# A change to a kernel

A Trainium2 kernel in raw Bass. Each change is traced through the code before it is run; then its result is given, and at the end why.

## The inputs

From the reference program:

~~~python
kernel_name = 'mk_dlrm_tower_d1_rec_r8_5eaf27'
~~~

The reference program's inputs, by name, type and shape:

~~~text
r_dense_x: float32 [2048, 128]
ids: int32 [2048, 26]
tbl_0: float32 [125000, 128]
tbl_1: float32 [1000, 128]
tbl_2: float32 [1000, 128]
tbl_3: float32 [12500, 128]
tbl_4: float32 [12500, 128]
tbl_5: float32 [1000, 128]
tbl_6: float32 [1250, 128]
tbl_7: float32 [1000, 128]
tbl_8: float32 [1000, 128]
tbl_9: float32 [1250, 128]
tbl_10: float32 [1000, 128]
tbl_11: float32 [1000, 128]
tbl_12: float32 [12500, 128]
tbl_13: float32 [12500, 128]
tbl_14: float32 [1250, 128]
tbl_15: float32 [1250, 128]
tbl_16: float32 [1000, 128]
tbl_17: float32 [1250, 128]
tbl_18: float32 [12500, 128]
tbl_19: float32 [12500, 128]
tbl_20: float32 [1000, 128]
tbl_21: float32 [1250, 128]
tbl_22: float32 [1250, 128]
tbl_23: float32 [1250, 128]
tbl_24: float32 [1250, 128]
tbl_25: float32 [12500, 128]
W_top1: float32 [479, 512]
b_top1: float32 [512]
W_top2: float32 [512, 256]
b_top2: float32 [256]
W_top3: float32 [256, 1]
~~~

## The kernel

This version passes the check below. Parts that the changes do not touch are left out, as marked.

~~~python
import concourse.bass as bass
from concourse import mybir
from contextlib import ExitStack
def dlrm_tower(nc, dense, ids, tables, w1, b1, w2, b2, w3, out):
    fp32, f32r = mybir.dt.float32, mybir.dt.float32r
    fp16, i32 = mybir.dt.float16, mybir.dt.int32
    ALU = mybir.AluOpType
    ACT = mybir.ActivationFunctionType
    P = 128
    B, D = dense.shape
    NF = len(tables)
    F = NF + 1
    FP = 32
    TILES = B // P
    SUPER = TILES // 2
    SB = 2 * P
    N1, N2 = w1.shape[1], w2.shape[1]
    PAIRS = F * (F - 1) // 2
    ZC = 3
    ZB = 3
    ZN = [F - 1 - i for i in range(0, F - 1, ZB)]
    ZAT = [ZB * sum(ZN[:b]) for b in range(len(ZN))]
    ZK = ZB * sum(ZN) // ZC
    assert ZK * ZC == ZB * sum(ZN) and ZK <= P
    QUADS = P // 4
    LOOKUPS = [[1, 2], [7, 8], [10, 11], [5, 16]]
    ONEHOT = [f for group in LOOKUPS for f in group]
    GROUPS = [[0, 3, 6, 9], [12, 13, 14, 15], [17, 18, 19], [20, 21, 22, 23], [4], [24, 25, NF]]
    SLOTS = [f for group in GROUPS for f in group]
    GATHERED = [f for f in SLOTS if f != NF]
    PARTS = [[0, 1, 2], [3], [4, 5]]
    IN_PART = [sum(f != NF for g in part for f in GROUPS[g]) for part in PARTS]
    DENSE_SLOT = SLOTS.index(NF)
    NG, NO = len(GATHERED), len(ONEHOT)
    ROWS = tables[ONEHOT[0]].shape[0]
    CH = 8
    RP = ROWS // CH
    RS = RP // 16 * 16
    NL = len(LOOKUPS)
    AT = [sum(len(x) for x in LOOKUPS[:g]) for g in range(NL)]
    HOTS = 3
    RING = 3
    assert (SUPER - 2) % RING == 0
    def slot(phase, t):
        return (2 * phase + t) % RING
    def first_tile(phase):
        return 0 if slot(phase, 0) < slot(phase, 1) else 1
    W1Z_RUNS = []
    row = 0
    for i in range(F - 1):
        at, left = ZAT[i // ZB] + i % ZB * ZN[i // ZB], F - 1 - i
        while left:
            n = min(left, ZK - at % ZK)
            W1Z_RUNS.append((at // ZK, at % ZK, row, n))
            at, row, left = at + n, row + n, left - n
    GP = 8
    QG = QUADS // GP
    assert QG * 4 * F <= 512
    assert sorted(ONEHOT + SLOTS) == list(range(F)) and all(tables[f].shape[0] == ROWS for f in ONEHOT)
    ROWT = [[("rows", t, g) for g in range(len(GROUPS))] for t in range(2)]
    PER = 2 * len(GROUPS)
    assert PER % 2 == 0
    def fill_of(s, name):
        n = name[1] if name[0] == "ids" else NL + len(GROUPS) * name[1] + name[2]
        return n % 2, s * (PER // 2) + n // 2 + 1
    ctx = ExitStack()
    with ctx:
        def sb(name, shape, dt):
            return ctx.enter_context(nc.sbuf_tensor(name, shape, dt))
        def pb(name, shape, dt):
            return ctx.enter_context(nc.psum_tensor(name, shape, dt))
        def sem(name):
            return ctx.enter_context(nc.semaphore(name))
# ... lines 74 to 84 left out
        slots_flat = [features[:, i].rearrange("p c f -> p (c f)") for i in range(RING)]
        ids_raw = slots_flat[0][:, 0:TILES * NF].bitcast(i32).rearrange("p (t f) -> p t f", t=TILES)
        ids_half = slots_flat[0][:, TILES * NF:TILES * NF + SB // 2].bitcast(fp16).rearrange("p (t k) -> p t k", t=2)[:, :, 0:SUPER * NO]
        denseT = sb("denseT", [P, RING, SB], fp32)
        gram_sb = sb("gram_sb", [P, 2, F, QUADS], fp32)
        grams, gramsT = gram_sb[:, 0], gram_sb[:, 1]
# ... lines 91 to 93 left out
        h1 = sb("h1", [P, N1 // P, SB], fp32)
        h2 = sb("h2", [P, 2, N2], fp32)
# ... lines 96 to 98 left out
        def place(flat, n):
            return flat[0:RP, n * CH * D:(n + 1) * CH * D].rearrange("p (k d) -> p k d", k=CH)
        rows1 = rows[:, 1].rearrange("p g d -> p (g d)")
        ROWS_PLACES, SLOT_PLACES = 2, P * FP // (CH * D)
# ... lines 103 to 107 left out
        w1z_hi = sb("w1z_hi", [ZK, ZC, N1], f32r)
        w1z_lo = sb("w1z_lo", [ZK, ZC, N1], f32r)
        w1d = sb("w1d", [P, N1], fp32)
        w2_sb = sb("w2_sb", [P, N1 // P, N2], fp32)
        w3_rows = sb("w3_rows", [P, N2], fp32)
        b1_sb = sb("b1_sb", [P, N1 // P], fp32)
        b2_rows = sb("b2_rows", [P, N2], fp32)
        ids_dram = nc.dram_tensor("ids_dram", (SUPER * NO, SB), fp16, kind="Internal").ap()
        fillp = [pb(f"fillp{i}", [P, 512], fp32) for i in range(2)]
        lookp = [pb(f"lookp{i}", [P, 512], fp32) for i in range(2)]
        gramp = [pb(f"gramp{i}", [P, 512], fp32) for i in range(2)]
        mlpp = pb("mlpp", [P, 2, 512], fp32)
        idsp = mlpp[0:SUPER * NO, 0, 0:P].bitcast(fp16)
        zp = [mlpp[0:ZK, 1, 0:ZC * P], gramp[1][0:ZK, 0:ZC * P]]
        ids_loaded = sem("ids_loaded")
        gather_ids_loaded = sem("gather_ids_loaded")
        table_loaded = [sem(f"table_loaded{k}") for k in range(NO)]
        w1z_loaded = sem("w1z_loaded")
        w1z_zeroed = sem("w1z_zeroed")
        weights_loaded = sem("weights_loaded")
        rows_gathered = [[sem(f"rows_gathered{i}_{part}") for part in range(len(PARTS))] for i in range(2)]
# ... lines 129 to 142 left out
        z_filled = sem("z_filled")
        zT_hi_ready = sem("zT_hi_ready")
        zT_lo_ready = sem("zT_lo_ready")
# ... lines 146 to 153 left out
        gram_filled = sem("gram_filled")
        gram_drained = sem("gram_drained")
        gram_turned = sem("gram_turned")
# ... lines 157 to 159 left out
        h2_filled = sem("h2_filled")
        h2_ready = sem("h2_ready")
        ids_stored = sem("ids_stored")
        ids_spread = sem("ids_spread")
        ids_shifted = sem("ids_shifted")
        y_ready = sem("y_ready")
        block = ctx.enter_context(nc.Block())
        def wait_filled(eng, s, name):
            bank, count = fill_of(s, name)
            eng.wait_ge(bank_filled[bank], count)
            return bank
        def wait_drained(eng, s, name):
            bank, count = fill_of(s, name)
            eng.wait_ge(bank_drained[bank], count)
        ID_RUNS = []
        for phase in range(RING):
# ... lines 176 to 180 left out
        def run_of(fs):
            return slice(fs[0], fs[-1] + 1, fs[1] - fs[0] if len(fs) > 1 else 1)
        dense_v = dense.rearrange("(p t) d -> p t d", t=TILES)
        @block.sync
        def _(sp):
            ids_v = ids.rearrange("(p t) f -> p t f", t=TILES)
            sp.dma_start(gather_ids[:, :, :], ids_v).then_inc(gather_ids_loaded, 16)
            for at, tiles in ID_RUNS:
                sp.dma_start(ids_raw[:, at, :], ids_v[:, tiles, :]).then_inc(ids_loaded, 16)
            def load_dense(t, tile):
                sp.dma_start(rows[:, t, DENSE_SLOT, :], dense_v[:, tile, :]).then_inc(dense_loaded[t], 16)
            for k, f in enumerate(ONEHOT):
                rows_v = tables[f].rearrange("(p k) d -> p k d", k=CH)
                sp.dma_start(table_raw[k][0:RS], rows_v[0:RS]).then_inc(table_loaded[k], 16)
                sp.dma_start(table_raw[k][RS:RP], rows_v[RS:RP]).then_inc(table_loaded[k], 16)
                if k < 2:
                    load_dense(k, k)
            sp.dma_start(w1d[:, :], w1[PAIRS:PAIRS + D, :]).then_inc(weights_loaded, 16)
            sp.dma_start(w2_sb[:, :, :], w2.rearrange("(c p) n -> p c n", p=P)).then_inc(weights_loaded, 16)
            sp.dma_start(w3_rows[:, :], bass.AP(w3.tensor, w3.offset, [[0, P], [1, N2]])).then_inc(weights_loaded, 16)
            sp.dma_start(b1_sb[:, :], b1.rearrange("(c p) -> p c", p=P),
                         allow_slow_non_contiguous=True).then_inc(weights_loaded, 16)
            sp.dma_start(b2_rows[:, :], bass.AP(b2.tensor, b2.offset, [[0, P], [1, N2]])).then_inc(weights_loaded, 16)
            sp.wait_ge(ids_ready, 1)
            sp.dma_start(ids_dram, ids_rows[0:SUPER * NO, :]).then_inc(ids_stored, 16)
            sp.wait_ge(ids_stored, 16)
            def spread_ids(u):
                sp.wait_ge(onehot_built, u * NO)
                row = ids_dram[bass.ds(u * NO, NO), :]
                sp.dma_start(ids_all[0:RP].rearrange("p g j c -> p (g j) c"),
                             bass.AP(row.tensor, row.offset, [[0, RP], [SB, NO], [1, SB]])).then_inc(ids_spread, 16)
            spread_ids(1)
            sp.wait_ge(w1z_zeroed, 2)
            for c, at, row, n in W1Z_RUNS:
                sp.dma_start(w1z_raw[c][at:at + n, :], w1[row:row + n, :]).then_inc(w1z_loaded, 16)
            for s in range(1, SUPER):
                for t in range(2):
                    wait_drained(sp, s - 1, ROWT[t][-1])
                    load_dense(t, bass.ds(s * 2 + t, 1))
                    if t == 0 and s < SUPER - 1:
                        spread_ids(s + 1)
            sp.wait_ge(y_ready, SUPER)
            sp.dma_start(out.rearrange("(p t) o -> p (t o)", t=TILES), y[:, :]).then_inc(out_stored, 16)
            sp.wait_ge(out_stored, 16)
        WEIGHTS = 5 * 16
        @block.gpsimd
        def _(pool):
            pool.memset(ids_rows[:, :].bitcast(fp32), 0.0).then_inc(ids_rows_zeroed, 1)
            pool.wait_ge(zeroed, 1)
            pool.affine_select(out=ident[:, :], in_=ident[:, :], compare_op=ALU.not_equal, fill=1.0,
                               base=0, pattern=[[-1, P]], channel_multiplier=1).then_inc(ident_made, 1)
            pool.iota(minus_row[:, :], [[0, 1]], base=0, channel_multiplier=-CH,
                      allow_small_or_imprecise_dtypes=True).then_inc(rows_numbered, 1)
            pool.wait_ge(gather_ids_loaded, 16)
            def gather(t, s):
                pool.sem_inc(gather_begun, 1)
                for part, groups in enumerate(PARTS):
                    for f in [f for g in groups for f in GROUPS[g] if f != NF]:
                        pool.indirect_dma_start(
                            rows[:, t, SLOTS.index(f), :], None, tables[f],
                            bass.IndirectOffsetOnAxis(ap=gather_ids[:, s * 2 + t, f:f + 1], axis=0)).then_inc(rows_gathered[t][part], 16)
            gather(0, 0)
            pool.wait_ge(lo_ready, ROWS_PLACES)
            gather(1, 0)
            for s in range(1, SUPER):
                for t in range(2):
                    wait_drained(pool, s - 1, ROWT[t][-1])
                    gather(t, s)
        @block.tensor
        def _(pe):
            def open_fill(s, name):
                bank, count = fill_of(s, name)
                if not isinstance(count, int) or count > 1:
                    pe.wait_ge(bank_drained[bank], count - 1)
                return bank
            def ids_fill(it, s, g):
                bank = open_fill(it, ("ids", g))
                for j in range(len(LOOKUPS[g])):
                    row = ident16[:, bass.ds(s * NO + AT[g] + j, 1)].to_broadcast([P, P])
                    last = pe.matmul(fillp[bank][:, j * SB:(j + 1) * SB], row, ids_rows[:, :], start=True, stop=True)
                last.then_inc(bank_filled[bank], 1)
            def lookup_part(s, k, n):
                g = max(x for x in range(NL) if AT[x] <= k)
                j = k - AT[g]
                half, c0 = n // 2, n % 2 * (CH // 2)
                first = isinstance(s, int) and s == 0
                if n == 0:
                    pe.wait_ge(onehot_half, s * NO + k + 1)
                    if first:
                        pe.wait_ge(hi_ready, k + 1)
                    if j == 0 and not (first and g < 2):
                        pe.wait_ge(lookup_drained, s * NL + g - 1)
                elif n == 1:
                    pe.wait_ge(onehot_built, s * NO + k + 1)
                elif n == 2 and first:
                    pe.wait_ge(lo_ready, k + 1)
                table = (table_hi, table_lo)[half]
                for c in range(c0, c0 + CH // 2):
                    last = pe.matmul(lookp[g % 2][:, j * SB:(j + 1) * SB], table[:, k, c, :], onehot[:, k % HOTS, c, :],
                                     start=(half == 0 and c == 0), stop=(half == 1 and c == CH - 1))
                if n == 3:
                    last.then_inc(looked_up, 1)
            def lookup(s, g):
                for j in range(len(LOOKUPS[g])):
                    for n in range(4):
                        lookup_part(s, AT[g] + j, n)
            def rows_fill(s, t, g):
                bank = open_fill(s, ("rows", t, g))
                part = [g in groups for groups in PARTS].index(True)
                if g == PARTS[part][0]:
                    pe.wait_ge(rows_gathered[t][part], (s + 1) * (16 * IN_PART[part]))
                if g == len(GROUPS) - 1:
                    pe.wait_ge(dense_loaded[t], (s + 1) * 16)
                slot = sum(len(x) for x in GROUPS[:g])
                for j in range(len(GROUPS[g])):
                    last = pe.transpose(fillp[bank][:, j * D:(j + 1) * D], rows[:, t, slot + j, :], ident[:, :])
                last.then_inc(bank_filled[bank], 1)
            def z_fill(s, t):
                pe.wait_ge(z_packed, s * 2 + t + 1)
                for c in range(ZC):
                    last = pe.transpose(zp[t][:, c * P:(c + 1) * P], z[:, t, c * ZK:(c + 1) * ZK], ident[:, :])
                last.then_inc(z_filled, 1)
            def features_ready(s, t):
                for name in ROWT[t][-2:]:
                    wait_drained(pe, s, name)
                pe.wait_ge(lookup_drained, s * NL + NL)
            def gram(s, phase, t, groups):
                for g in groups:
                    if g >= 2:
                        pe.wait_ge(gram_drained, (s * 2 + t) * GP + g - 1)
                    elif g == 0 and not (isinstance(s, int) and s == 0 and t == 0):
                        pe.wait_ge(gram_drained, (s * 2 + t) * GP)
                    for q in range(QG):
                        at = 4 * (g * QG + q)
                        quad = features[:, slot(phase, t), at:at + 4, :]
                        last = pe.matmul(gramp[g % 2][:, q * 4 * F:(q + 1) * 4 * F],
                                         quad.rearrange("d j f -> d (j f)"), quad[:, :, 0:F], start=True, stop=True)
                    last.then_inc(gram_filled, 1)
            def units(n):
                return mlpp[:, n // 2, n % 2 * SB:(n % 2 + 1) * SB]
            def layer1_dense(phase, half):
                for n in (2 * half, 2 * half + 1):
                    pe.matmul(units(n), w1d[:, n * P:(n + 1) * P], denseT[:, phase, :],
                              start=(n % 2 == 0), stop=False, skip_group_check=True)
            def layer1(n):
                for c in range(ZC):
                    for w, zT in ((w1z_hi, zT_hi), (w1z_hi, zT_lo), (w1z_lo, zT_hi)):
                        last = pe.matmul(units(n), w[:, c, n * P:(n + 1) * P], zT[:, c, :],
                                         start=False, stop=(c == ZC - 1 and w is w1z_lo), skip_group_check=True)
                if n % 2 == 1:
                    last.then_inc(h1_filled, 1)
            def layer2(u, t, half):
                for c in (2 * half, 2 * half + 1):
                    if t == 0 and c % 2 == 0:
                        pe.wait_ge(h1_ready, u * 2 + c // 2 + 1)
                    last = pe.matmul(mlpp[:, 0, t * N2:(t + 1) * N2], h1[:, c, t * P:(t + 1) * P], w2_sb[:, c, :],
                                     start=(c == 0), stop=(c == N1 // P - 1))
                if t == 1 and half == 1:
                    last.then_inc(h2_filled, 1)
            def next_layer1(u):
                pe.wait_ge(h2_ready, u + 1)
            def gram_beside_lookups(s, phase, t):
                parts = [(k, n) for k in range(t * NO // 2, (t + 1) * NO // 2) for n in range(4)]
                gram(s, phase, t, (0,))
                for g in range(1, GP):
                    gram(s, phase, t, (g,))
                    for k, n in parts[2 * (g - 1):2 * g if g < GP - 1 else len(parts)]:
                        lookup_part(s + 1, k, n)
            def superblock(s, phase):
                mlp = not (isinstance(s, int) and s == 0)
                ahead = not (isinstance(s, int) and s == SUPER - 1)
                if mlp:
                    before = (phase - 1) % RING
                    rows_fill(s, 0, 0)
                    rows_fill(s, 0, 1)
                    layer1_dense(before, 0)
                    rows_fill(s, 0, 2)
                    z_fill(s - 1, 1)
                for g in (3, 4, 5):
                    rows_fill(s, 0, g)
                if mlp:
                    pe.wait_ge(zT_lo_ready, s * 2)
                    layer1_dense(before, 1)
                    for n in range(N1 // P):
                        layer1(n)
                features_ready(s, 0)
                if not ahead:
                    gram(s, phase, 0, (0, 1))
                    layer2(s - 1, 0, 0)
                    gram(s, phase, 0, (2, 3))
                    layer2(s - 1, 0, 1)
                    gram(s, phase, 0, (4, 5))
                    layer2(s - 1, 1, 0)
                    gram(s, phase, 0, (6, 7))
                    for g in range(4):
                        rows_fill(s, 1, g)
                    layer2(s - 1, 1, 1)
                    z_fill(s, 0)
                    rows_fill(s, 1, 4)
                    rows_fill(s, 1, 5)
                    next_layer1(s - 1)
                    features_ready(s, 1)
                    gram(s, phase, 1, (0, 1, 2))
                    layer1_dense(phase, 0)
                    gram(s, phase, 1, (3, 4))
                    pe.wait_ge(zT_lo_ready, s * 2 + 1)
                    layer1_dense(phase, 1)
                    gram(s, phase, 1, (5, 6, 7))
                    z_fill(s, 1)
                    pe.wait_ge(zT_lo_ready, s * 2 + 2)
                    for n in range(N1 // P):
                        layer1(n)
                    for t in range(2):
                        for half in range(2):
                            layer2(s, t, half)
                    return
                gram_beside_lookups(s, phase, 0)
                rows_fill(s, 1, 0)
                rows_fill(s, 1, 1)
                if mlp:
                    layer2(s - 1, 0, 0)
                rows_fill(s, 1, 2)
                if mlp:
# ... lines 404 to 430 left out
            pe.wait_ge(pads_zeroed, 2)
            superblock(0, 0)
            pe.wait_ge(pads_zeroed, RING)
            pe.wait_ge(w1z_hi_ready, 1)
            pe.wait_ge(w1z_lo_ready, 1)
            pe.wait_ge(weights_loaded, WEIGHTS)
            with pe.Fori(0, (SUPER - 2) // RING) as i:
                for n in range(1, RING + 1):
                    superblock(i * RING + n, n % RING)
            superblock(SUPER - 1, (SUPER - 1) % RING)
        @block.scalar
        def _(act):
            def copy(o, i):
                return act.activation(o, i, ACT.Copy)
            def drain_rows(s, phase, t, g):
                bank = wait_filled(act, s, ("rows", t, g))
                dst = features[:, slot(phase, t)].rearrange("d (q j) f -> d f j q", j=4)
                src = fillp[bank][:, :].rearrange("d (f j q) -> d f j q", j=4, q=QUADS)
                fs = GROUPS[g]
                def copy_rows(fs):
                    if run_of(fs).step > 1 or len(fs) == 1:
                        return copy(dst[:, run_of(fs)], src[:, 0:len(fs)])
                    return copy(dst.rearrange("d f j q -> d j q f")[:, :, :, run_of(fs)],
                                src[:, 0:len(fs)].rearrange("d f j q -> d j q f"))
                if NF in fs:
                    copy_rows(fs)
                    at = fs.index(NF) * P
                    last = copy(denseT[:, phase, t * P:(t + 1) * P], fillp[bank][:, at:at + P])
                else:
                    last = copy_rows(fs)
                last.then_inc(bank_drained[bank], 1)
            def drain_gram(s, t, g):
                act.wait_ge(gram_filled, s * (2 * GP) + GP * t + g + 1)
                for j in range(4):
                    src = gramp[g % 2][32 * j:32 * j + 32, 0:QG * 4 * F].rearrange("f (q c) -> f c q", q=QG)
                    last = copy(grams[32 * j:32 * j + 32, :, g * QG:(g + 1) * QG], src[:, j * F:(j + 1) * F])
                last.then_inc(gram_drained, 1)
            def drain_ids(it, g):
                bank = wait_filled(act, it, ("ids", g))
                n = len(LOOKUPS[g]) * SB
                act.activation(ids_all[:, g].rearrange("p j c -> p (j c)")[:, 0:n], fillp[bank][:, 0:n], ACT.Identity,
                               bias=minus_row[:, :]).then_inc(bank_drained[bank], 1)
            def drain_lookup(s, phase, g):
                act.wait_ge(looked_up, s * NO + AT[g] + len(LOOKUPS[g]))
                a, b = sorted((slot(phase, 0), slot(phase, 1)))
                dst = features[:, a:b + 1:b - a][:, :, :, run_of(LOOKUPS[g])]
                n = len(LOOKUPS[g])
                copy(dst, lookp[g % 2][:, 0:n * SB].rearrange("d (f t c) -> d t c f", f=n, t=2)).then_inc(lookup_drained, 1)
            def high_z(s, t):
                act.wait_ge(z_filled, s * 2 + t + 1)
                copy(zT_hi[:, :, t * P:(t + 1) * P],
                     zp[t].rearrange("k (c n) -> k c n", c=ZC)).then_inc(zT_hi_ready, 1)
            def relu1(u, half):
                act.wait_ge(h1_filled, u * 2 + half + 1)
                for n in (2 * half, 2 * half + 1):
                    last = act.activation(h1[:, n, :], mlpp[:, half, n % 2 * SB:(n % 2 + 1) * SB],
                                          ACT.Relu, bias=b1_sb[:, n:n + 1])
                last.then_inc(h1_ready, 1)
            def high_w1z():
                act.wait_ge(w1z_loaded, 16 * len(W1Z_RUNS))
                for c in range(ZC):
                    last = copy(w1z_hi[:, c], w1z_raw[c])
                last.then_inc(w1z_hi_ready, 1)
            def drain_grams(s, t, groups):
                if groups[0] == 0 and not (isinstance(s, int) and s == 0 and t == 0):
                    act.wait_ge(gram_turned, s * 2 + t)
                for g in groups:
                    drain_gram(s, t, g)
            def superblock(s, phase):
                mlp = not (isinstance(s, int) and s == 0)
                ahead = not (isinstance(s, int) and s == SUPER - 1)
                after = (phase + 1) % RING
                if mlp:
                    for g in range(3):
                        drain_rows(s, phase, 0, g)
                    high_z(s - 1, 1)
                for g in (3, 4, 5):
                    drain_rows(s, phase, 0, g)
                if mlp:
                    relu1(s - 1, 0)
                    relu1(s - 1, 1)
                drain_grams(s, 0, range(GP))
                if ahead:
                    drain_lookup(s + 1, after, 0)
                    drain_lookup(s + 1, after, 1)
                if not mlp:
                    high_w1z()
                for g in range(4):
                    drain_rows(s, phase, 1, g)
                if not ahead:
                    high_z(s, 0)
                drain_rows(s, phase, 1, 4)
                drain_rows(s, phase, 1, 5)
                if ahead:
                    high_z(s, 0)
                    drain_grams(s, 1, range(0, 6))
                    drain_lookup(s + 1, after, 2)
                    drain_grams(s, 1, range(6, GP))
                    drain_lookup(s + 1, after, 3)
                else:
                    drain_grams(s, 1, range(GP))
            act.wait_ge(rows_numbered, 1)
            act.wait_ge(ids_transposed, 1)
            act.wait_ge(ids_rows_zeroed, 1)
            copy(ids_rows[0:SUPER * NO, :].rearrange("k (t q j) -> k t j q", j=4, q=QUADS),
                 idsp.rearrange("k (t j q) -> k t j q", j=4, q=QUADS)).then_inc(ids_ready, 1)
            for k in range(NO):
                if k in AT:
                    drain_ids(0, AT.index(k))
                act.wait_ge(table_loaded[k], 32)
                copy(table_hi[:, k], table_raw[k]).then_inc(hi_ready, 1)
                if k in (3, 5):
                    drain_lookup(0, 0, k // 2 - 1)
            drain_lookup(0, 0, NL - 2)
            for g in range(3):
                drain_rows(0, 0, 0, g)
            drain_lookup(0, 0, NL - 1)
            act.wait_ge(lo_ready, NO)
            superblock(0, 0)
            act.wait_ge(w1z_lo_ready, 1)
            with act.Fori(0, (SUPER - 2) // RING) as i:
                for n in range(1, RING + 1):
                    superblock(i * RING + n, n % RING)
            superblock(SUPER - 1, (SUPER - 1) % RING)
            high_z(SUPER - 1, 1)
            relu1(SUPER - 1, 0)
            relu1(SUPER - 1, 1)
        @block.vector
        def _(dve):
            def build(s, k):
                g = max(x for x in range(NL) if AT[x] <= k)
                j = k - AT[g]
                if isinstance(s, int) and s == 0:
                    if j == 0:
                        wait_drained(dve, 0, ("ids", g))
                elif k == 0:
                    dve.wait_ge(ids_spread, s * 16)
                    numbers = ids_all[0:RP].rearrange("p g j c -> p (g j c)")
                    dve.tensor_scalar(numbers, numbers, minus_row[0:RP, :], None, ALU.add).then_inc(ids_shifted, 1)
                    dve.wait_ge(ids_shifted, s)
                if k >= HOTS:
                    dve.wait_ge(looked_up, s * NO + k - HOTS + 1)
                elif k == 0 and not (isinstance(s, int) and s == 0):
                    dve.wait_ge(looked_up, s * NO)
                for c in range(CH):
                    last = dve.tensor_scalar(onehot[:, k % HOTS, c, :], ids_all[0:RP, g, j, :],
                                             float(c), None, ALU.is_equal)
                    if c == CH // 2 - 1:
                        last.then_inc(onehot_half, 1)
                        dve.wait_ge(onehot_half, s * NO + k + 1)
                last.then_inc(onehot_built, 1)
                dve.wait_ge(onehot_built, s * NO + k + 1)
            def pack(s, t):
                dve.wait_ge(gram_drained, (s * 2 + t + 1) * GP)
                if not (isinstance(s, int) and s == 0 and t == 0):
                    dve.wait_ge(z_packed, s * 2 + t)
                dve.transpose(gramsT[:, :, :].rearrange("p g f -> p (g f)"),
                              grams[:, :, :].rearrange("p g q -> p (g q)")).then_inc(gram_turned, 1)
                dve.wait_ge(gram_turned, s * 2 + t + 1)
                if not (isinstance(s, int) and s == 0):
                    dve.wait_ge(z_filled, s * 2 + t - 1)
                flat = gramsT[:, :, :].rearrange("p g f -> p (g f)")
                for b, n in enumerate(ZN):
                    at = ZB * b * FP + ZB * b + 1
                    rows_b = bass.AP(flat.tensor, flat.offset + at, [flat.ap[0], [FP + 1, ZB], [1, n]])
                    last = dve.tensor_copy(z[:, t, ZAT[b]:ZAT[b] + ZB * n].rearrange("p (r n) -> p r n", r=ZB), rows_b)
                last.then_inc(z_packed, 1)
            def low_z(s, t):
                dve.wait_ge(zT_hi_ready, s * 2 + t + 1)
                dve.tensor_tensor(zT_lo[:, :, t * P:(t + 1) * P], zp[t].rearrange("k (c n) -> k c n", c=ZC),
                                  zT_hi[:, :, t * P:(t + 1) * P], ALU.subtract).then_inc(zT_lo_ready, 1)
            def layer3(u):
                dve.wait_ge(h2_filled, u + 1)
                bias = bass.AP(b2_rows[:, :].tensor, b2_rows[:, :].offset, [b2_rows[:, :].ap[0], [0, 2], [1, N2]])
                dve.tensor_tensor(h2[:, :, :], mlpp[:, 0, :].rearrange("p (t n) -> p t n", t=2), bias,
                                  ALU.add).then_inc(h2_ready, 1)
                dve.wait_ge(h2_ready, u + 1)
                for t in range(2):
                    last = dve.scalar_tensor_tensor(h2[:, t, :], h2[:, t, :], 0.0, w3_rows[:, :], ALU.max, ALU.mult,
                                                    accum_out=y[:, bass.ds(u * 2 + t, 1)])
                last.then_inc(y_ready, 1)
            def low_w1z():
                dve.wait_ge(w1z_hi_ready, 1)
                for c in range(ZC):
                    last = dve.tensor_tensor(w1z_lo[:, c], w1z_raw[c], w1z_hi[:, c], ALU.subtract)
                last.then_inc(w1z_lo_ready, 1)
            def superblock(s):
                mlp = not (isinstance(s, int) and s == 0)
                ahead = not (isinstance(s, int) and s == SUPER - 1)
                if mlp:
                    low_z(s - 1, 1)
                if ahead:
                    for k in range(6):
                        build(s + 1, k)
                pack(s, 0)
                if not mlp:
                    low_w1z()
                low_z(s, 0)
                if mlp:
                    layer3(s - 1)
                if ahead:
                    build(s + 1, 6)
                    build(s + 1, 7)
                pack(s, 1)
            dve.memset(ident[:, :], 0.0).then_inc(zeroed, 1)
            dve.wait_ge(ident_made, 1)
            dve.tensor_copy(ident16[:, :], ident[:, :]).then_inc(ident16_made, 1)
            dve.wait_ge(ident16_made, 1)
            dve.wait_ge(ids_loaded, 16 * len(ID_RUNS))
# ... lines 640 to 642 left out
            def split(k):
                dve.wait_ge(hi_ready, k + 1)
                dve.tensor_tensor(table_lo[:, k], table_raw[k], table_hi[:, k], ALU.subtract).then_inc(lo_ready, 1)
            dve.wait_ge(ids_transposed, 1)
            for i in (0, 1):
                dve.memset(features[:, i, :, F:FP], 0.0).then_inc(pads_zeroed, 1)
            for k in range(NO):
                split(k)
                build(0, k)
            dve.wait_ge(lo_ready, NO)
            dve.memset(features[:, 2, :, F:FP], 0.0).then_inc(pads_zeroed, 1)
            dve.memset(h1[:, :, :], 0.0).then_inc(w1z_zeroed, 1)
            dve.memset(h2[:, :, :], 0.0).then_inc(w1z_zeroed, 1)
            superblock(0)
            with dve.Fori(0, (SUPER - 2) // RING) as i:
                for n in range(1, RING + 1):
                    superblock(i * RING + n)
            superblock(SUPER - 1)
            low_z(SUPER - 1, 1)
            layer3(SUPER - 1)
_TABLES = [f"tbl_{i}" for i in range(26)]
_INS = ["r_dense_x", "ids"] + _TABLES + ["W_top1", "b_top1", "W_top2", "b_top2", "W_top3"]
def kernel(**inputs):
    import numpy as _np
    import concourse.bacc as _bacc
    from concourse import mybir as _mybir
    from concourse.bass_utils import run_bass_kernel_spmd as _run
    nc = _bacc.Bacc("TRN2", target_bir_lowering=False, num_devices=1)
    arrays, args = {}, {}
    for name in _INS:
        a = _np.ascontiguousarray(inputs[name])
        arrays[f"in_{name}"] = a
        args[name] = nc.dram_tensor(f"in_{name}", a.shape, _mybir.dt.from_np(a.dtype), kind="ExternalInput").ap()
    out = nc.dram_tensor("out_y", (arrays["in_r_dense_x"].shape[0], 1), _mybir.dt.float32, kind="ExternalOutput").ap()
    dlrm_tower(nc, args["r_dense_x"], args["ids"], [args[n] for n in _TABLES],
               args["W_top1"], args["b_top1"], args["W_top2"], args["b_top2"], args["W_top3"], out)
    r = _run(nc, [arrays], core_ids=[0])
    return r.results[0]["out_y"]
~~~

## The check

Each version is built for the chip and then run in the instruction-level simulator with its race detector on. The run must end, and the outputs must be finite and agree with the reference within bounds. A version can fail by a data race, a semaphore race, a deadlock, NaN or inf, wrong values, a read of memory that it has not written, or a refusal by the build. The simulator fills memory that was never written with NaN and refuses most reads of bytes that still belong to an earlier tile. The race detector takes semaphore waits and drains, with what follows from them, as order. Queue order serves between TensorE's matmuls and transposes, except in the row-tile case below; on another engine it does not order a compute instruction's write after an earlier compute instruction's read, whatever the distance. It also counts as data races, when nothing orders them, two engines on one PSUM bank and 32-partition quadrant, reads included; two matmuls from different row tiles of one tiling mode into one bank and quadrant; and two Pool instructions in which different Q7 cores both read or both write the same 16 partitions, the cores being counted from each operand's start partition. A wait on an engine's compute instruction covers its earlier compute instructions. Most reads of SBUF or PSUM bytes last written under another tensor's name are refused, padding included.

## Change 1, to the kernel above

~~~diff
--- before.py
+++ after.py
@@ -55,7 +55,8 @@
             at, row, left = at + n, row + n, left - n
     GP = 8
     QG = QUADS // GP
-    assert QG * 4 * F <= 512
+    GW, GC = [FP, FP, FP, F], F - 1
+    assert QG * 4 * GC <= 512
     assert sorted(ONEHOT + SLOTS) == list(range(F)) and all(tables[f].shape[0] == ROWS for f in ONEHOT)
     ROWT = [[("rows", t, g) for g in range(len(GROUPS))] for t in range(2)]
     PER = 2 * len(GROUPS)
@@ -119,6 +120,11 @@
         mlpp = pb("mlpp", [P, 2, 512], fp32)
         idsp = mlpp[0:SUPER * NO, 0, 0:P].bitcast(fp16)
         zp = [mlpp[0:ZK, 1, 0:ZC * P], gramp[1][0:ZK, 0:ZC * P]]
+        spare = slots_flat[[x for x in range(RING) if x not in (slot((SUPER - 1) % RING, 0), slot((SUPER - 1) % RING, 1))][0]]
+        w1z = spare[0:ZK, 0:ZC * N1].rearrange("p (c n) -> p c n", c=ZC)
+        zT = spare[0:ZK, ZC * N1:ZC * (N1 + SB)].rearrange("p (t c n) -> p t c n", t=2, c=ZC)
+        tile_h1p = [lookp, [mlpp[:, 0, :], mlpp[:, 1, :]]]
+        tile_h2p = [fillp[0][:, 0:N2], fillp[1][:, 0:N2]]
         ids_loaded = sem("ids_loaded")
         gather_ids_loaded = sem("gather_ids_loaded")
         table_loaded = [sem(f"table_loaded{k}") for k in range(NO)]
@@ -163,7 +169,17 @@
         ids_spread = sem("ids_spread")
         ids_shifted = sem("ids_shifted")
         y_ready = sem("y_ready")
+        grams_zeroed = sem("grams_zeroed")
+        gram_drained_dve = sem("gram_drained_dve")
+        w1z_joined = sem("w1z_joined")
+        zT_ready = sem("zT_ready")
+        tile_h1_filled = sem("tile_h1_filled")
+        tile_h1_ready = sem("tile_h1_ready")
+        tile_h2_filled = sem("tile_h2_filled")
+        tile_h2_ready = sem("tile_h2_ready")
         block = ctx.enter_context(nc.Block())
+        def tile_unit(t, n):
+            return tile_h1p[t][n // 2][:, n % 2 * P:(n % 2 + 1) * P]
         def wait_filled(eng, s, name):
             bank, count = fill_of(s, name)
             eng.wait_ge(bank_filled[bank], count)
@@ -219,7 +235,7 @@
                     load_dense(t, bass.ds(s * 2 + t, 1))
                     if t == 0 and s < SUPER - 1:
                         spread_ids(s + 1)
-            sp.wait_ge(y_ready, SUPER)
+            sp.wait_ge(y_ready, SUPER + 1)
             sp.dma_start(out.rearrange("(p t) o -> p (t o)", t=TILES), y[:, :]).then_inc(out_stored, 16)
             sp.wait_ge(out_stored, 16)
         WEIGHTS = 5 * 16
@@ -263,7 +279,7 @@
                 g = max(x for x in range(NL) if AT[x] <= k)
                 j = k - AT[g]
                 half, c0 = n // 2, n % 2 * (CH // 2)
-                first = isinstance(s, int) and s == 0
+                first = s == 0
                 if n == 0:
                     pe.wait_ge(onehot_half, s * NO + k + 1)
                     if first:
@@ -306,15 +322,18 @@
                 pe.wait_ge(lookup_drained, s * NL + NL)
             def gram(s, phase, t, groups):
                 for g in groups:
-                    if g >= 2:
+                    if g >= 2 and s * 2 + t == TILES - 1:
+                        pe.wait_ge((gram_drained, gram_drained_dve)[g % 2], (1 - g % 2) * (s * 2 + t) * GP + g // 2)
+                    elif g >= 2:
                         pe.wait_ge(gram_drained, (s * 2 + t) * GP + g - 1)
-                    elif g == 0 and not (isinstance(s, int) and s == 0 and t == 0):
+                    elif g == 0 and s + t > 0:
                         pe.wait_ge(gram_drained, (s * 2 + t) * GP)
                     for q in range(QG):
                         at = 4 * (g * QG + q)
                         quad = features[:, slot(phase, t), at:at + 4, :]
-                        last = pe.matmul(gramp[g % 2][:, q * 4 * F:(q + 1) * 4 * F],
-                                         quad.rearrange("d j f -> d (j f)"), quad[:, :, 0:F], start=True, stop=True)
+                        last = pe.matmul(gramp[g % 2][0:sum(GW), q * 4 * GC:(q + 1) * 4 * GC],
+                                         quad.rearrange("d j f -> d (j f)")[:, 0:sum(GW)], quad[:, :, 0:GC],
+                                         start=True, stop=True)
                     last.then_inc(gram_filled, 1)
             def units(n):
                 return mlpp[:, n // 2, n % 2 * SB:(n % 2 + 1) * SB]
@@ -337,6 +356,24 @@
                                      start=(c == 0), stop=(c == N1 // P - 1))
                 if t == 1 and half == 1:
                     last.then_inc(h2_filled, 1)
+            def tile_dense(phase, t):
+                for n in range(N1 // P):
+                    pe.matmul(tile_unit(t, n), w1d[:, n * P:(n + 1) * P], denseT[:, phase, t * P:(t + 1) * P],
+                              start=(n % 2 == 0), stop=False, skip_group_check=True)
+            def tile_layer1(t, half):
+                pe.wait_ge(w1z_joined, 1)
+                pe.wait_ge(zT_ready, t + 1)
+                for n in (2 * half, 2 * half + 1):
+                    for c in range(ZC):
+                        last = pe.matmul(tile_unit(t, n), w1z[:, c, n * P:(n + 1) * P], zT[:, t, c, :],
+                                         start=False, stop=(c == ZC - 1), skip_group_check=True)
+                last.then_inc(tile_h1_filled, 1)
+            def tile_layer2(t):
+                for c in range(N1 // P):
+                    pe.wait_ge(tile_h1_ready, t * 2 + c // 2 + 1)
+                    last = pe.matmul(tile_h2p[t], h1[:, c, t * P:(t + 1) * P], w2_sb[:, c, :],
+                                     start=(c == 0), stop=(c == N1 // P - 1))
+                last.then_inc(tile_h2_filled, 1)
             def next_layer1(u):
                 pe.wait_ge(h2_ready, u + 1)
             def gram_beside_lookups(s, phase, t):
@@ -347,8 +384,8 @@
                     for k, n in parts[2 * (g - 1):2 * g if g < GP - 1 else len(parts)]:
                         lookup_part(s + 1, k, n)
             def superblock(s, phase):
-                mlp = not (isinstance(s, int) and s == 0)
-                ahead = not (isinstance(s, int) and s == SUPER - 1)
+                mlp = s > 0
+                ahead = s < SUPER - 1
                 if mlp:
                     before = (phase - 1) % RING
                     rows_fill(s, 0, 0)
@@ -371,28 +408,26 @@
                     layer2(s - 1, 0, 1)
                     gram(s, phase, 0, (4, 5))
                     layer2(s - 1, 1, 0)
-                    gram(s, phase, 0, (6, 7))
+                    gram(s, phase, 0, (6,))
+                    layer2(s - 1, 1, 1)
+                    gram(s, phase, 0, (7,))
                     for g in range(4):
                         rows_fill(s, 1, g)
-                    layer2(s - 1, 1, 1)
                     z_fill(s, 0)
+                    tile_dense(phase, 0)
                     rows_fill(s, 1, 4)
                     rows_fill(s, 1, 5)
+                    tile_layer1(0, 0)
+                    features_ready(s, 1)
+                    gram(s, phase, 1, range(GP))
                     next_layer1(s - 1)
-                    features_ready(s, 1)
-                    gram(s, phase, 1, (0, 1, 2))
-                    layer1_dense(phase, 0)
-                    gram(s, phase, 1, (3, 4))
-                    pe.wait_ge(zT_lo_ready, s * 2 + 1)
-                    layer1_dense(phase, 1)
-                    gram(s, phase, 1, (5, 6, 7))
+                    tile_dense(phase, 1)
+                    tile_layer1(0, 1)
+                    tile_layer2(0)
                     z_fill(s, 1)
-                    pe.wait_ge(zT_lo_ready, s * 2 + 2)
-                    for n in range(N1 // P):
-                        layer1(n)
-                    for t in range(2):
-                        for half in range(2):
-                            layer2(s, t, half)
+                    tile_layer1(1, 0)
+                    tile_layer1(1, 1)
+                    tile_layer2(1)
                     return
                 gram_beside_lookups(s, phase, 0)
                 rows_fill(s, 1, 0)
@@ -434,10 +469,8 @@
             pe.wait_ge(w1z_hi_ready, 1)
             pe.wait_ge(w1z_lo_ready, 1)
             pe.wait_ge(weights_loaded, WEIGHTS)
-            with pe.Fori(0, (SUPER - 2) // RING) as i:
-                for n in range(1, RING + 1):
-                    superblock(i * RING + n, n % RING)
-            superblock(SUPER - 1, (SUPER - 1) % RING)
+            for s in range(1, SUPER):
+                superblock(s, s % RING)
         @block.scalar
         def _(act):
             def copy(o, i):
@@ -461,9 +494,12 @@
                 last.then_inc(bank_drained[bank], 1)
             def drain_gram(s, t, g):
                 act.wait_ge(gram_filled, s * (2 * GP) + GP * t + g + 1)
+                if s + t + g == 0:
+                    act.wait_ge(grams_zeroed, 1)
                 for j in range(4):
-                    src = gramp[g % 2][32 * j:32 * j + 32, 0:QG * 4 * F].rearrange("f (q c) -> f c q", q=QG)
-                    last = copy(grams[32 * j:32 * j + 32, :, g * QG:(g + 1) * QG], src[:, j * F:(j + 1) * F])
+                    at = slice(FP * j, FP * j + GW[j])
+                    src = gramp[g % 2][at, 0:QG * 4 * GC].rearrange("f (q c) -> f c q", q=QG)
+                    last = copy(grams[at, 0:GC, g * QG:(g + 1) * QG], src[:, j * GC:(j + 1) * GC])
                 last.then_inc(gram_drained, 1)
             def drain_ids(it, g):
                 bank = wait_filled(act, it, ("ids", g))
@@ -480,6 +516,15 @@
                 act.wait_ge(z_filled, s * 2 + t + 1)
                 copy(zT_hi[:, :, t * P:(t + 1) * P],
                      zp[t].rearrange("k (c n) -> k c n", c=ZC)).then_inc(zT_hi_ready, 1)
+            def copy_z(s, t):
+                act.wait_ge(z_filled, s * 2 + t + 1)
+                copy(zT[:, t], zp[t].rearrange("k (c n) -> k c n", c=ZC)).then_inc(zT_ready, 1)
+            def tile_relu1(t, half):
+                act.wait_ge(tile_h1_filled, t * 2 + half + 1)
+                for n in (2 * half, 2 * half + 1):
+                    last = act.activation(h1[:, n, t * P:(t + 1) * P], tile_unit(t, n),
+                                          ACT.Relu, bias=b1_sb[:, n:n + 1])
+                last.then_inc(tile_h1_ready, 1)
             def relu1(u, half):
                 act.wait_ge(h1_filled, u * 2 + half + 1)
                 for n in (2 * half, 2 * half + 1):
@@ -492,13 +537,13 @@
                     last = copy(w1z_hi[:, c], w1z_raw[c])
                 last.then_inc(w1z_hi_ready, 1)
             def drain_grams(s, t, groups):
-                if groups[0] == 0 and not (isinstance(s, int) and s == 0 and t == 0):
+                if groups[0] == 0 and s + t > 0:
                     act.wait_ge(gram_turned, s * 2 + t)
                 for g in groups:
                     drain_gram(s, t, g)
             def superblock(s, phase):
-                mlp = not (isinstance(s, int) and s == 0)
-                ahead = not (isinstance(s, int) and s == SUPER - 1)
+                mlp = s > 0
+                ahead = s < SUPER - 1
                 after = (phase + 1) % RING
                 if mlp:
                     for g in range(3):
@@ -518,7 +563,7 @@
                 for g in range(4):
                     drain_rows(s, phase, 1, g)
                 if not ahead:
-                    high_z(s, 0)
+                    copy_z(s, 0)
                 drain_rows(s, phase, 1, 4)
                 drain_rows(s, phase, 1, 5)
                 if ahead:
@@ -528,7 +573,12 @@
                     drain_grams(s, 1, range(6, GP))
                     drain_lookup(s + 1, after, 3)
                 else:
-                    drain_grams(s, 1, range(GP))
+                    tile_relu1(0, 0)
+                    drain_grams(s, 1, range(0, GP, 2))
+                    tile_relu1(0, 1)
+                    copy_z(s, 1)
+                    tile_relu1(1, 0)
+                    tile_relu1(1, 1)
             act.wait_ge(rows_numbered, 1)
             act.wait_ge(ids_transposed, 1)
             act.wait_ge(ids_rows_zeroed, 1)
@@ -548,19 +598,14 @@
             act.wait_ge(lo_ready, NO)
             superblock(0, 0)
             act.wait_ge(w1z_lo_ready, 1)
-            with act.Fori(0, (SUPER - 2) // RING) as i:
-                for n in range(1, RING + 1):
-                    superblock(i * RING + n, n % RING)
-            superblock(SUPER - 1, (SUPER - 1) % RING)
-            high_z(SUPER - 1, 1)
-            relu1(SUPER - 1, 0)
-            relu1(SUPER - 1, 1)
+            for s in range(1, SUPER):
+                superblock(s, s % RING)
         @block.vector
         def _(dve):
             def build(s, k):
                 g = max(x for x in range(NL) if AT[x] <= k)
                 j = k - AT[g]
-                if isinstance(s, int) and s == 0:
+                if s == 0:
                     if j == 0:
                         wait_drained(dve, 0, ("ids", g))
                 elif k == 0:
@@ -570,7 +615,7 @@
                     dve.wait_ge(ids_shifted, s)
                 if k >= HOTS:
                     dve.wait_ge(looked_up, s * NO + k - HOTS + 1)
-                elif k == 0 and not (isinstance(s, int) and s == 0):
+                elif k == 0 and s > 0:
                     dve.wait_ge(looked_up, s * NO)
                 for c in range(CH):
                     last = dve.tensor_scalar(onehot[:, k % HOTS, c, :], ids_all[0:RP, g, j, :],
@@ -581,13 +626,16 @@
                 last.then_inc(onehot_built, 1)
                 dve.wait_ge(onehot_built, s * NO + k + 1)
             def pack(s, t):
-                dve.wait_ge(gram_drained, (s * 2 + t + 1) * GP)
-                if not (isinstance(s, int) and s == 0 and t == 0):
+                last_tile = s * 2 + t == TILES - 1
+                dve.wait_ge(gram_drained, (s * 2 + t + 1) * GP - last_tile * GP // 2)
+                if last_tile:
+                    dve.wait_ge(gram_drained_dve, GP // 2)
+                if s + t > 0:
                     dve.wait_ge(z_packed, s * 2 + t)
-                dve.transpose(gramsT[:, :, :].rearrange("p g f -> p (g f)"),
-                              grams[:, :, :].rearrange("p g q -> p (g q)")).then_inc(gram_turned, 1)
+                dve.transpose(gramsT[:, 0:GC, :].rearrange("p g f -> p (g f)"),
+                              grams[:, 0:GC, :].rearrange("p g q -> p (g q)")).then_inc(gram_turned, 1)
                 dve.wait_ge(gram_turned, s * 2 + t + 1)
-                if not (isinstance(s, int) and s == 0):
+                if s > 0:
                     dve.wait_ge(z_filled, s * 2 + t - 1)
                 flat = gramsT[:, :, :].rearrange("p g f -> p (g f)")
                 for b, n in enumerate(ZN):
@@ -614,23 +662,48 @@
                 for c in range(ZC):
                     last = dve.tensor_tensor(w1z_lo[:, c], w1z_raw[c], w1z_hi[:, c], ALU.subtract)
                 last.then_inc(w1z_lo_ready, 1)
+            def join_w1z():
+                for c in range(ZC):
+                    last = dve.tensor_tensor(w1z[:, c], w1z_hi[:, c], w1z_lo[:, c], ALU.add)
+                last.then_inc(w1z_joined, 1)
+            def drain_gram(g):
+                dve.wait_ge(gram_filled, (TILES - 1) * GP + g + 1)
+                for j in range(4):
+                    at = slice(FP * j, FP * j + GW[j])
+                    src = gramp[g % 2][at, 0:QG * 4 * GC].rearrange("f (q c) -> f c q", q=QG)
+                    last = dve.tensor_copy(grams[at, 0:GC, g * QG:(g + 1) * QG], src[:, j * GC:(j + 1) * GC])
+                last.then_inc(gram_drained_dve, 1)
+            def tile_layer3(t):
+                dve.wait_ge(y_ready, SUPER - 1 + t)
+                dve.wait_ge(tile_h2_filled, t + 1)
+                dve.tensor_tensor(h2[:, t, :], tile_h2p[t], b2_rows[:, :], ALU.add).then_inc(tile_h2_ready, 1)
+                dve.wait_ge(tile_h2_ready, t + 1)
+                dve.scalar_tensor_tensor(h2[:, t, :], h2[:, t, :], 0.0, w3_rows[:, :], ALU.max, ALU.mult,
+                                         accum_out=y[:, TILES - 2 + t:TILES - 1 + t]).then_inc(y_ready, 1)
             def superblock(s):
-                mlp = not (isinstance(s, int) and s == 0)
-                ahead = not (isinstance(s, int) and s == SUPER - 1)
+                mlp, ahead = s > 0, s < SUPER - 1
                 if mlp:
                     low_z(s - 1, 1)
-                if ahead:
-                    for k in range(6):
-                        build(s + 1, k)
+                if not ahead:
+                    join_w1z()
+                    layer3(s - 1)
+                    pack(s, 0)
+                    for g in range(1, GP, 2):
+                        drain_gram(g)
+                    pack(s, 1)
+                    tile_layer3(0)
+                    tile_layer3(1)
+                    return
+                for k in range(6):
+                    build(s + 1, k)
                 pack(s, 0)
                 if not mlp:
                     low_w1z()
                 low_z(s, 0)
                 if mlp:
                     layer3(s - 1)
-                if ahead:
-                    build(s + 1, 6)
-                    build(s + 1, 7)
+                build(s + 1, 6)
+                build(s + 1, 7)
                 pack(s, 1)
             dve.memset(ident[:, :], 0.0).then_inc(zeroed, 1)
             dve.wait_ge(ident_made, 1)
@@ -650,16 +723,13 @@
                 split(k)
                 build(0, k)
             dve.wait_ge(lo_ready, NO)
+            dve.memset(grams[FP * 3:P, :, :], 0.0).then_inc(grams_zeroed, 1)
             dve.memset(features[:, 2, :, F:FP], 0.0).then_inc(pads_zeroed, 1)
             dve.memset(h1[:, :, :], 0.0).then_inc(w1z_zeroed, 1)
             dve.memset(h2[:, :, :], 0.0).then_inc(w1z_zeroed, 1)
             superblock(0)
-            with dve.Fori(0, (SUPER - 2) // RING) as i:
-                for n in range(1, RING + 1):
-                    superblock(i * RING + n)
-            superblock(SUPER - 1)
-            low_z(SUPER - 1, 1)
-            layer3(SUPER - 1)
+            for s in range(1, SUPER):
+                superblock(s)
 _TABLES = [f"tbl_{i}" for i in range(26)]
 _INS = ["r_dense_x", "ids"] + _TABLES + ["W_top1", "b_top1", "W_top2", "b_top2", "W_top3"]
 def kernel(**inputs):
~~~

### Trace

1. Hunks in order.
 - `GW, GC = [FP, FP, FP, F], F - 1` gives GW = [32, 32, 32, 27] and GC = 26.
 - `spare`, `w1z`, `zT` alias a feature slot. `tile_h1p` aliases `lookp` and `mlpp`; `tile_h2p` aliases `fillp`.
 - Eight semaphores are added, and `tile_unit` is defined.
 - Sync waits for `y_ready` SUPER + 1.
 - `first` becomes `s == 0`, and the loops are unrolled in Python.
 - `gram` uses 123 output partitions, 104 columns per quad and a split wait for the last tile.
 - `tile_dense`, `tile_layer1` and `tile_layer2` are added, and the last superblock is reordered.
 - The scalar engine gets a narrower `drain_gram`, `copy_z` and `tile_relu1`, and drains only the even groups of the last tile.
 - The vector engine gets a narrower transpose in `pack`, `join_w1z`, `drain_gram`, `tile_layer3` and a memset of `grams[96:128]`.

2. Gram shapes. F = 27, since there are 26 tables plus the dense slot. sum(GW) = 123, and the stationary operand is the first 123 of 4·32 columns, so the fourth item keeps f = 0..26. QUADS = 32, GP = 8 and QG = 4, so a bank holds 4·104 = 416 ≤ 512 columns. The drain for j = 0..2 reads partitions 32j..32j+31, and for j = 3 partitions 96..122. All of these are written by the matmul.

3. Does the transpose read unwritten rows of `grams`? Partitions 123..127 are no longer drained. `dve.memset(grams[FP * 3:P, :, :], 0.0).then_inc(grams_zeroed, 1)` fills them, and the scalar engine waits for it at s + t + g == 0. Those input rows are covered.

4. Does the transpose still write everything that `pack` reads afterwards? The destination is `gramsT[:, 0:GC, :]`, flat elements 0..26·32−1 = 0..831 of 864. The later copy still uses `flat = gramsT[:, :, :]` and starts at `ZB * b * FP + ZB * b + 1` with steps `[FP + 1, ZB], [1, n]`.
 - b = 0: at = 1, n = 26; the runs start at 1, 34 and 67.
 - b = 4: at = 12·33 + 1 = 397, n = 14; the last run is 463..476.
 - b = 8: at = 24·33 + 1 = 793, n = 2; the runs are 793..794, 826..827 and 859..860.

 The last run lies in row 26, f = 27 and 28, beyond 831. Before the change the transpose covered all 27 rows, and these two elements were the zero products of the padding with feature 26.

5. Can another printed write supply flat elements 859 and 860 of `gramsT`? The new memset covers `grams`, which is `gram_sb[:, 0]`, and only partitions 96..127. The scalar and vector drains also write `grams`, never `gramsT`. The only printed writer of `gramsT` is the shortened transpose. Some allocation and aliasing lines are left out, and no claim is made on them. A table placed at the start of `gram_sb` by `place(flat, 0)` would end at element 1024, while these lie at 864 + 859 = 1723. Nothing printed writes them.

6. Are those copied values harmless? ZAT[8] = 3·(126 − 2) = 372, so the run lands in z columns 376 and 377, which are rows 124 and 125 of chunk c = 2 (ZK = 126). `W1Z_RUNS` has no rows for i = 26, so the weights there are the zeros of the memset. Zero times NaN is NaN, so the zero weight would not mask it. The read already occurs in `pack(0, 0)`, and it recurs for every tile.

7. PSUM in the last superblock. `tile_dense(phase, 0)` writes `lookp` after `features_ready(s, 0)` has waited for `lookup_drained` s·NL + NL. `tile_dense(phase, 1)` writes both `mlpp` banks after `next_layer1(s - 1)` (h2_ready), and after `tile_layer1(0, 0)` has waited for `zT_ready` 1, which means `copy_z` has read `zp[0]`. `tile_h2p` uses both fill banks after `features_ready(s, 1)` has waited for groups 4 and 5. These orders hold.

8. Split gram drain. For the last tile g = 2 waits for `gram_drained` 8(2s+1) + 1, g = 3 for `gram_drained_dve` 1, g = 6 for the base + 3, and g = 7 for 3. Group 1 reuses bank 1 after g = 0 has waited for the previous tile's full eight. `pack` waits for the total minus 4 and for 4 on the vector count. `z_fill(s, 1)` into `gramp[1]` waits for `z_packed`, behind those drains. The counts agree.

9. Spare slot. (SUPER − 2) % 3 == 0, so the last phase is 1, with slots 2 and 0; spare is 1. Its last reader is the gram of (s−1, t = 1). `join_w1z` follows `low_z(s - 1, 1)`, which waits through `zT_hi_ready` and `z_filled` on TensorE work issued after that gram. The Trainium skill says matmuls complete in program order. The extent is 1536 + 768 = 2304 of 4096 elements. The exact dtype of `features` is left out.

10. Activation and output chain. `tile_relu1` writes `h1` after `tile_h1_filled`, behind the previous superblock's `layer2` reads. `tile_layer3(t)` waits for `y_ready` SUPER − 1 + t, so `h2` reuse is ordered. The total is SUPER − 1 from `layer3` plus two, which equals SUPER + 1 and matches sync's wait.

11. Cycle search in the tail. PE issues `layer2(s - 1, 1, 1)` before gram 7. The vector engine runs `layer3(s - 1)` and then `pack(s, 0)`, whose drains come from the scalar engine without waiting for either. `copy_z(s, 0)` comes after four row drains that PE fills before `z_fill(s, 0)`. `tile_relu1(0, 0)` needs `tile_layer1(0, 0)`, which needs `zT_ready` 1 and `w1z_joined`. No loop appears.

12. Weighing. The tail's banks, counts and spare slot hold in the printed lines. The narrowed transpose leaves row 26 of `gramsT` unwritten while the b = 8 copy still reads two elements of it, certain on every schedule and met in the first tile. The forecast is a failure by reading never-written memory. NaN carried into z and the outputs would be the other face of the same fault, if the read were not refused.

Verdict before the run: it reads memory that it has not written, or goes out of bounds (chance of passing: 8 in 100).

### Result

The version read memory that it had not written, or went out of bounds.

~~~text
RuntimeError: Attempt to read data for sbuf tensor gram_sb (id: 18) accessed memory that's partially uninitialized
~~~

## Trying a fix

Step 4 found it: the message's partially uninitialized `gram_sb` is row 26 of `gramsT`, flat elements 859 and 860. The repair must give that row zeros before the first copy. Writing it in `pack(0, 0)` keeps the narrowed transpose and the place where the row was first written.

~~~diff
--- before.py
+++ after.py
@@ -633,4 +633,6 @@
                 if s + t > 0:
                     dve.wait_ge(z_packed, s * 2 + t)
+                if s + t == 0:
+                    dve.memset(gramsT[:, GC:F, :], 0.0)
                 dve.transpose(gramsT[:, 0:GC, :].rearrange("p g f -> p (g f)"),
                               grams[:, 0:GC, :].rearrange("p g q -> p (g q)")).then_inc(gram_turned, 1)
~~~

The memset fills flat elements 832..863 in all partitions, and no later transpose touches them. The existing wait on `gram_turned` follows a later vector instruction, so it covers the memset before the copy reads. No semaphore count changes, and the write comes no earlier than the old transpose did. The remaining risk is a tail fault the first tile hid: an order over the spare slot or a PSUM bank, whose printed counts agree. Chance of passing: 86 in 100.

The patched version passed the check.

The run confirms that zeroing row 26 of `gramsT` once removes the refused read and that no second fault stood behind it in the check; the patched version was not run on a chip. The patch cures the fault: the bytes read are now defined. It gives up no part of the change, adds no wait, and costs one vector instruction in `pack(0, 0)`. The try's "must give that row zeros" is too strong, since the check asks only that the bytes be written and the outputs stay right. A memset of the row beside the one of `grams` in the vector engine's setup should also serve, though other uses of `gram_sb` may stand in the left-out lines.

## Why change 1 failed

The deciding rule, that a vector copy's read of never-written bytes is refused, comes from the check and the message. The message names no instruction, but the patch differs only in zeroing row 26 in `pack(0, 0)`, and the b = 8 copy there is the first printed read of that row. Before the change the full transpose wrote row 26 for every tile, so the copy never met unwritten bytes there.

On a chip (not run) old bytes would enter z columns 376 and 377. `W1Z_RUNS` loads no weight rows there, so finite bytes would likely vanish against zeros, while NaN or inf bits would spoil the output. Harm depends on the leftovers.

The trace in hindsight. Step 4 decided it, and step 6 followed the two elements to the right columns.

Step 5's placement of a table in `gram_sb` is a conditional on left-out lines, and step 6's zero weights rest on the unprinted aliasing of `w1z_raw`. The result settles step 5's doubt: nothing left out had written the whole region read. No second fault was named. The patched version keeps the bank, count and spare-slot code that steps 7 to 11 closed.

To carry over. When a producer's extent is narrowed, run each consumer's access pattern to its last block and check that some earlier write still covers every element it reads, including padding elements that only meet zero weights.
